# Repacking the pair interactions by quads of fields: 248 full units, two extra xt slots, new stack slots, and reordered plan and semaphore counts

A Trainium2 kernel in raw Bass, reviewed for correctness before it was run.

## The reference

~~~python
import numpy as np
import jax
import jax.numpy as jnp
def _softmax(x, axis=-1):
    return jax.nn.softmax(x, axis=axis)
def _gelu(x):
    return jax.nn.gelu(x, approximate=True)
def _silu(x):
    return jax.nn.silu(x)
def _sigmoid(x):
    return jax.nn.sigmoid(x)
def _layernorm(x, axis=-1, eps=1e-05):
    m = jnp.mean(x, axis=axis, keepdims=True)
    v = jnp.var(x, axis=axis, keepdims=True)
    return (x - m) / jnp.sqrt(v + eps)
def _scatter_add(tgt, idx, src, axis=0):
    return tgt.at[idx].add(src)
def _segment_sum(src, seg, n):
    return jax.ops.segment_sum(src, seg, n)
kernel_name = 'mk_dlrm_tower_d1_rec_r8_a5f555'
def setup_inputs(seed: int=0):
    np.random.seed(seed)
    _w = jnp.asarray
    def _rec_inputs():
        import jax
        import jax.numpy as jnp
        _tk = jax.random.key(seed)
        dense_ctx = jax.random.normal(jax.random.fold_in(_tk, 190), (2048, 16), jnp.float32)
        ids = jnp.stack([jax.random.randint(jax.random.fold_in(_tk, 200 + f), (2048,), 0, v, jnp.int32) for f, v in enumerate([1000, 125000, 1250, 12500, 12500, 1250, 1000, 1000, 12500, 12500, 125000, 12500, 125000, 12500, 1250, 1000, 1250, 1250, 12500, 1000, 12500, 1000, 1000, 1000, 1000, 1000, 1250, 1250, 1000, 1000, 1000, 1000])], axis=1)
        tbl_0 = 0.05 * jax.random.normal(jax.random.fold_in(_tk, 500 + 0), (1000, 64), jnp.float32)
        tbl_1 = 0.05 * jax.random.normal(jax.random.fold_in(_tk, 500 + 1), (125000, 64), jnp.float32)
        tbl_2 = 0.05 * jax.random.normal(jax.random.fold_in(_tk, 500 + 2), (1250, 64), jnp.float32)
        tbl_3 = 0.05 * jax.random.normal(jax.random.fold_in(_tk, 500 + 3), (12500, 64), jnp.float32)
        tbl_4 = 0.05 * jax.random.normal(jax.random.fold_in(_tk, 500 + 4), (12500, 64), jnp.float32)
        tbl_5 = 0.05 * jax.random.normal(jax.random.fold_in(_tk, 500 + 5), (1250, 64), jnp.float32)
        tbl_6 = 0.05 * jax.random.normal(jax.random.fold_in(_tk, 500 + 6), (1000, 64), jnp.float32)
        tbl_7 = 0.05 * jax.random.normal(jax.random.fold_in(_tk, 500 + 7), (1000, 64), jnp.float32)
        tbl_8 = 0.05 * jax.random.normal(jax.random.fold_in(_tk, 500 + 8), (12500, 64), jnp.float32)
        tbl_9 = 0.05 * jax.random.normal(jax.random.fold_in(_tk, 500 + 9), (12500, 64), jnp.float32)
        tbl_10 = 0.05 * jax.random.normal(jax.random.fold_in(_tk, 500 + 10), (125000, 64), jnp.float32)
        tbl_11 = 0.05 * jax.random.normal(jax.random.fold_in(_tk, 500 + 11), (12500, 64), jnp.float32)
        tbl_12 = 0.05 * jax.random.normal(jax.random.fold_in(_tk, 500 + 12), (125000, 64), jnp.float32)
        tbl_13 = 0.05 * jax.random.normal(jax.random.fold_in(_tk, 500 + 13), (12500, 64), jnp.float32)
        tbl_14 = 0.05 * jax.random.normal(jax.random.fold_in(_tk, 500 + 14), (1250, 64), jnp.float32)
        tbl_15 = 0.05 * jax.random.normal(jax.random.fold_in(_tk, 500 + 15), (1000, 64), jnp.float32)
        tbl_16 = 0.05 * jax.random.normal(jax.random.fold_in(_tk, 500 + 16), (1250, 64), jnp.float32)
        tbl_17 = 0.05 * jax.random.normal(jax.random.fold_in(_tk, 500 + 17), (1250, 64), jnp.float32)
        tbl_18 = 0.05 * jax.random.normal(jax.random.fold_in(_tk, 500 + 18), (12500, 64), jnp.float32)
        tbl_19 = 0.05 * jax.random.normal(jax.random.fold_in(_tk, 500 + 19), (1000, 64), jnp.float32)
        tbl_20 = 0.05 * jax.random.normal(jax.random.fold_in(_tk, 500 + 20), (12500, 64), jnp.float32)
        tbl_21 = 0.05 * jax.random.normal(jax.random.fold_in(_tk, 500 + 21), (1000, 64), jnp.float32)
        tbl_22 = 0.05 * jax.random.normal(jax.random.fold_in(_tk, 500 + 22), (1000, 64), jnp.float32)
        tbl_23 = 0.05 * jax.random.normal(jax.random.fold_in(_tk, 500 + 23), (1000, 64), jnp.float32)
        tbl_24 = 0.05 * jax.random.normal(jax.random.fold_in(_tk, 500 + 24), (1000, 64), jnp.float32)
        tbl_25 = 0.05 * jax.random.normal(jax.random.fold_in(_tk, 500 + 25), (1000, 64), jnp.float32)
        tbl_26 = 0.05 * jax.random.normal(jax.random.fold_in(_tk, 500 + 26), (1250, 64), jnp.float32)
        tbl_27 = 0.05 * jax.random.normal(jax.random.fold_in(_tk, 500 + 27), (1250, 64), jnp.float32)
        tbl_28 = 0.05 * jax.random.normal(jax.random.fold_in(_tk, 500 + 28), (1000, 64), jnp.float32)
        tbl_29 = 0.05 * jax.random.normal(jax.random.fold_in(_tk, 500 + 29), (1000, 64), jnp.float32)
        tbl_30 = 0.05 * jax.random.normal(jax.random.fold_in(_tk, 500 + 30), (1000, 64), jnp.float32)
        tbl_31 = 0.05 * jax.random.normal(jax.random.fold_in(_tk, 500 + 31), (1000, 64), jnp.float32)
        _rk = jax.random.fold_in(_tk, 7)
        W_top1 = 0.0428746 * jax.random.normal(jax.random.fold_in(_tk, 801), (544, 512), jnp.float32)
        W_top2 = 0.0441942 * jax.random.normal(jax.random.fold_in(_tk, 802), (512, 256), jnp.float32)
        W_top3 = 0.0625 * jax.random.normal(jax.random.fold_in(_tk, 803), (256, 1), jnp.float32)
        b_top1 = jnp.zeros((512,), jnp.float32)
        b_top2 = jnp.zeros((256,), jnp.float32)
        return (dense_ctx, ids, tbl_0, tbl_1, tbl_2, tbl_3, tbl_4, tbl_5, tbl_6, tbl_7, tbl_8, tbl_9, tbl_10, tbl_11, tbl_12, tbl_13, tbl_14, tbl_15, tbl_16, tbl_17, tbl_18, tbl_19, tbl_20, tbl_21, tbl_22, tbl_23, tbl_24, tbl_25, tbl_26, tbl_27, tbl_28, tbl_29, tbl_30, tbl_31, W_top1, b_top1, W_top2, b_top2, W_top3)
    dense_ctx, ids, tbl_0, tbl_1, tbl_2, tbl_3, tbl_4, tbl_5, tbl_6, tbl_7, tbl_8, tbl_9, tbl_10, tbl_11, tbl_12, tbl_13, tbl_14, tbl_15, tbl_16, tbl_17, tbl_18, tbl_19, tbl_20, tbl_21, tbl_22, tbl_23, tbl_24, tbl_25, tbl_26, tbl_27, tbl_28, tbl_29, tbl_30, tbl_31, W_top1, b_top1, W_top2, b_top2, W_top3 = _rec_inputs()
    def _L0_rec_setup():
        import jax, jax.numpy as jnp
        import numpy as np
        B, F, D = (512, 32, 64)
        II, JJ = np.triu_indices(F, k=1)
        P = II.shape[0]
        key = jax.random.key(seed)
        kx, kk = jax.random.split(key)
        x = jax.random.normal(kx, (B, F, D), dtype=jnp.float32)
        kernels = jax.random.normal(kk, (P, D, D), dtype=jnp.float32) * 0.001
        return {'x': x, 'kernels': kernels}
    _L0_rec_all = _L0_rec_setup()
    _L0_rec_in = {k: v for k, v in _L0_rec_all.items() if k in ('kernels',)}
    del _L0_rec_all
    return {'dense_ctx': dense_ctx, 'ids': ids, 'tbl_0': tbl_0, 'tbl_1': tbl_1, 'tbl_2': tbl_2, 'tbl_3': tbl_3, 'tbl_4': tbl_4, 'tbl_5': tbl_5, 'tbl_6': tbl_6, 'tbl_7': tbl_7, 'tbl_8': tbl_8, 'tbl_9': tbl_9, 'tbl_10': tbl_10, 'tbl_11': tbl_11, 'tbl_12': tbl_12, 'tbl_13': tbl_13, 'tbl_14': tbl_14, 'tbl_15': tbl_15, 'tbl_16': tbl_16, 'tbl_17': tbl_17, 'tbl_18': tbl_18, 'tbl_19': tbl_19, 'tbl_20': tbl_20, 'tbl_21': tbl_21, 'tbl_22': tbl_22, 'tbl_23': tbl_23, 'tbl_24': tbl_24, 'tbl_25': tbl_25, 'tbl_26': tbl_26, 'tbl_27': tbl_27, 'tbl_28': tbl_28, 'tbl_29': tbl_29, 'tbl_30': tbl_30, 'tbl_31': tbl_31, 'W_top1': W_top1, 'b_top1': b_top1, 'W_top2': W_top2, 'b_top2': b_top2, 'W_top3': W_top3, 'L0_rec_kernels': _L0_rec_in['kernels']}
def reference(dense_ctx, ids, tbl_0, tbl_1, tbl_2, tbl_3, tbl_4, tbl_5, tbl_6, tbl_7, tbl_8, tbl_9, tbl_10, tbl_11, tbl_12, tbl_13, tbl_14, tbl_15, tbl_16, tbl_17, tbl_18, tbl_19, tbl_20, tbl_21, tbl_22, tbl_23, tbl_24, tbl_25, tbl_26, tbl_27, tbl_28, tbl_29, tbl_30, tbl_31, W_top1, b_top1, W_top2, b_top2, W_top3, L0_rec_kernels):
    import jax
    import jax.numpy as jnp
    def _L0_rec_ref(x, kernels):
        import jax, jax.numpy as jnp
        import numpy as np
        B, F, D = (512, 32, 64)
        II, JJ = np.triu_indices(F, k=1)
        P = II.shape[0]
        z = jnp.sum(x, axis=-1)
        xi = x[:, II, :]
        xj = x[:, JJ, :]
        outer = jnp.einsum('bpd,pde,bpe->bp', xi, kernels, xj)
        return jnp.concatenate([z, outer], axis=1)
    e = jnp.stack([tbl_0[ids[:, 0]], tbl_1[ids[:, 1]], tbl_2[ids[:, 2]], tbl_3[ids[:, 3]], tbl_4[ids[:, 4]], tbl_5[ids[:, 5]], tbl_6[ids[:, 6]], tbl_7[ids[:, 7]], tbl_8[ids[:, 8]], tbl_9[ids[:, 9]], tbl_10[ids[:, 10]], tbl_11[ids[:, 11]], tbl_12[ids[:, 12]], tbl_13[ids[:, 13]], tbl_14[ids[:, 14]], tbl_15[ids[:, 15]], tbl_16[ids[:, 16]], tbl_17[ids[:, 17]], tbl_18[ids[:, 18]], tbl_19[ids[:, 19]], tbl_20[ids[:, 20]], tbl_21[ids[:, 21]], tbl_22[ids[:, 22]], tbl_23[ids[:, 23]], tbl_24[ids[:, 24]], tbl_25[ids[:, 25]], tbl_26[ids[:, 26]], tbl_27[ids[:, 27]], tbl_28[ids[:, 28]], tbl_29[ids[:, 29]], tbl_30[ids[:, 30]], tbl_31[ids[:, 31]]], axis=1)
    z = _L0_rec_ref(e, L0_rec_kernels)
    z = z.reshape(z.shape[0], -1)
    h = jnp.concatenate([z, dense_ctx], axis=1)
    h = jnp.maximum(h @ W_top1 + b_top1, 0.0)
    h = jnp.maximum(h @ W_top2 + b_top2, 0.0)
    y = h @ W_top3
    return y
_drawn_inputs = setup_inputs
def setup_inputs(seed=0):
    import zlib
    import numpy as np
    out = dict(_drawn_inputs(seed))
    spreads = {'b_top1': (0.0, 0.1), 'b_top2': (0.0, 0.1)}
    factors = {'L0_rec_kernels': 64.0}
    for name, (base, spread) in spreads.items():
        noise = np.random.default_rng([zlib.crc32(name.encode()), seed]).standard_normal(out[name].shape)
        drawn = base * np.exp(spread * noise) if base else spread * noise
        out[name] = jnp.asarray(drawn.astype(out[name].dtype))
    for name, factor in factors.items():
        out[name] = (out[name] * factor).astype(out[name].dtype)
    return out
~~~

## The kernel before

This version passed the check below.

~~~python
import concourse.bass as bass
from concourse import mybir
from contextlib import ExitStack, nullcontext
P = 128
BATCH, FIELDS, DIM = 2048, 32, 64
DENSE = 16
N1, N2 = 512, 256
COUPLES = FIELDS // 2
TILE = 512
TILES = BATCH // TILE
ROWSETS = TILE // P
GATHER_SLOTS = 4
Y_SLOTS = 2
X_BANKS = 3
PROD_SLOTS = 4
QUADS = 4
STACK_SLOTS = 4
UNITS_PER_CHUNK = 64
RAW_CHUNKS = 16
RAW_SLOTS = 4
RAW_EARLY = 8
RAW_LATE_SLOTS = 2
def interaction_units():
    units = []
    for i in range(FIELDS - 2, -1, -1):
        couples = list(range((i + 1) // 2 if i % 2 else i // 2, COUPLES))
        if i % 2 == 0:
            couples.reverse()
        units += [(i, m) for m in couples]
    for j in range(0, len(units), 2):
        if units[j][1] > units[j + 1][1]:
            units[j], units[j + 1] = units[j + 1], units[j]
    return units
def single(unit):
    return unit[0] == 2 * unit[1]
UNITS = interaction_units()
PAIRS = FIELDS * (FIELDS - 1) // 2
BLOCKS = 2 * len(UNITS)
CHUNKS = len(UNITS) // UNITS_PER_CHUNK
RAW_BLOCKS = BLOCKS // RAW_CHUNKS
def last_product(wanted):
    return max(u // 2 for u, unit in enumerate(UNITS) if wanted(*unit))
def last_of_step(i):
    return last_product(lambda a, _: a == i)
def last_of_couple(m):
    return last_product(lambda _, b: b == m)
def first_of_step(i):
    return min(u for u, unit in enumerate(UNITS) if unit[0] == i) // 2
N_PROD = len(UNITS) // 2
N_GROUPS = N_PROD // 2
GROUPS_PER_CHUNK = UNITS_PER_CHUNK // QUADS
FIELDS_AT = first_of_step(0)
AHEAD = 6
assert N_PROD % Y_SLOTS == 0 and N_PROD % PROD_SLOTS == 0 and (FIELDS + 1) % X_BANKS == 0
def plan():
    lows = {0: [FIELDS - STACK_SLOTS, FIELDS - STACK_SLOTS - 1]}
    def low_after(j, latest):
        return max(j, min(j + 1 + j % 2, latest))
    order = [("high", FIELDS - STACK_SLOTS), ("high", FIELDS - STACK_SLOTS - 1)]
    group = 0
    for j in range(N_PROD):
        if j == FIELDS_AT:
            order.append(("fields",))
        order.append(("product", j))
        if j % 2 == 0 and j // 2 < RAW_CHUNKS - RAW_EARLY:
            order.append(("split k", RAW_EARLY + j // 2))
        if j == FIELDS_AT + 1:
            order.append(("read fields",))
        order += [("low", f) for f in lows.pop(j, ())]
        for i in range(FIELDS - 2, 0, -1):
            if last_of_step(i) == j:
                f = i - STACK_SLOTS
                if f >= 0:
                    order.append(("high", f))
                    lows.setdefault(low_after(j, first_of_step(f) - 1), []).append(f)
                if 0 <= f - 1 < FIELDS - AHEAD:
                    order.append(("transpose", f - 1))
        if j % 2 == 1 and j >= 3:
            order.append(("sum", group))
            group += 1
        for n, step in enumerate((1, 2, 3, 4, 6)):
            if j == FIELDS_AT + step:
                order.append(("transpose", 2 * FIELDS - 1 - n))
                if n < STACK_SLOTS - 1:
                    order.append(("high", 2 * FIELDS - 1 - n))
                    lows.setdefault(low_after(j, N_PROD - 1), []).append(2 * FIELDS - 1 - n)
    order.append(("sum", group))
    order.append(("transpose", 2 * FIELDS - AHEAD))
    assert not lows
    return order
ORDER = plan()
def z_row(u):
    c, r = divmod(u, UNITS_PER_CHUNK)
    s, q = divmod(r, QUADS)
    return c, 32 * q + 2 * s
def field_row(f):
    s, q = divmod(f // 2, QUADS)
    return 32 * q + 2 * s + f % 2
DENSE_ROW = 2 * (COUPLES // QUADS)
EVACS = [*range(CHUNKS - 1), CHUNKS, CHUNKS - 1]
N_EVACS = len(EVACS)
J1, J2 = N1 // P, N2 // P
MLP_STEPS = [(layer, b, j) for layer, n in ((1, J1), (2, J2), (3, 1)) for b in range(2) for j in range(n)]
MLP = len(MLP_STEPS)
MLP_PASSES = TILES // 2
def mlp_at(layer, b, j):
    return MLP_STEPS.index((layer, b, j))
def tower_program(nc, dense_t, ids, tables, pair_k, w1, b1, w2, b2, w3, sums, out):
    f32, f32r, i32 = mybir.dt.float32, mybir.dt.float32r, mybir.dt.int32
    ACT = mybir.ActivationFunctionType
    ALU = mybir.AluOpType
    with ExitStack() as ctx:
        def sb(name, shape, dt):
            return ctx.enter_context(nc.sbuf_tensor(name, shape, dt))
        def bank(name, shape):
            return ctx.enter_context(nc.psum_tensor(name, shape, f32))
        def sem(name):
            return ctx.enter_context(nc.semaphore(name))
        k_split = sb("k_split", [P, BLOCKS, DIM], f32r)
        x_hi = sb("x_hi", [P, STACK_SLOTS, TILE], f32r)
        x_lo = sb("x_lo", [P, STACK_SLOTS, TILE], f32r)
        xt = sb("xt", [P, COUPLES, TILE], f32)
        prod = sb("prod", [P, PROD_SLOTS, 2 * TILE], f32)
        rows = sb("rows", [P, GATHER_SLOTS, ROWSETS, 2, DIM], f32)
        twice = sb("twice", [P, 2, ROWSETS, 2, DIM], f32)
        sums_sb = sb("sums_sb", [P, TILE], f32)
        ids_now = sb("ids_now", [P, ROWSETS * FIELDS], i32)
        ones_strip = sb("ones_strip", [P, 62], f32)
        ident = sb("ident", [P, P], f32)
        b1_sb = sb("b1_sb", [P, J1], f32)
        b2_sb = sb("b2_sb", [P, J2], f32)
        w3_sb = sb("w3_sb", [P, J2], f32)
        xt_flat = xt[:, :, :].rearrange("p m b -> p (m b)")
        raw_cols = RAW_BLOCKS * DIM
        raw = [xt_flat[0:DIM, r * raw_cols:(r + 1) * raw_cols].rearrange("p (k e) -> p k e", e=DIM)
               for r in range(RAW_SLOTS)]
        prod_flat = prod[:, :, :].rearrange("p s b -> p (s b)").rearrange("p (s b) -> p s b", b=TILE)
        rows_flat = rows[:, :, :, :, :].rearrange("p s c h d -> p (s c h d)").rearrange(
            "p (s b) -> p s b", b=TILE)
        w1_sb = xt[:, COUPLES - CHUNKS - 1:COUPLES, :]
        w2_sb = twice[:, :, :, :, :].rearrange("p h c a d -> p (h c a d)").rearrange("p (k n) -> p k n", k=J1)
        h_in_first = COUPLES - 2 * (CHUNKS + 1)
        h_in = [xt[:, h_in_first:h_in_first + CHUNKS + 1, :], prod_flat[:, 0:CHUNKS + 1, :]]
        h1 = [xt[:, J2:J2 + J1, :], rows_flat]
        h2 = [xt[:, 0:J2, :], prod_flat[:, CHUNKS + 1:CHUNKS + 1 + J2, :]]
        y_sb = [prod_flat[0:1, CHUNKS + 1 + J2, :], sums_sb[0:1, :]]
        y_banks = [bank(f"y{i}", [P, 2, TILE]) for i in range(Y_SLOTS)]
        acc = bank("acc", [P, TILE])
        x_banks = [bank(f"x{i}", [P, TILE]) for i in range(X_BANKS)]
        mlp_bank = [y_banks[b // 2][:, b % 2, :] for b in range(2 * Y_SLOTS)] + \
            [x[:] for x in x_banks] + [acc[:]]
        ids_loaded = sem("ids_loaded")
        ident_zeroed = sem("ident_zeroed")
        strip_zeroed = sem("strip_zeroed")
        consts_made = sem("consts_made")
        raw_loaded = [sem(f"raw_loaded{r}") for r in range(RAW_SLOTS)]
        k_high = sem("k_high")
        k_ready = sem("k_ready")
        pool_passed = sem("pool_passed")
        act_passed = sem("act_passed")
        gathered = [sem(f"gathered{s}") for s in range(GATHER_SLOTS)]
        doubled = sem("doubled")
        transposed = sem("transposed")
        xt_copied = sem("xt_copied")
        high_made = sem("high_made")
        x_free = sem("x_free")
        y_full = sem("y_full")
        y_free = sem("y_free")
        summed = sem("summed")
        fields_summed = sem("fields_summed")
        acc_read = sem("acc_read")
        stored = sem("stored")
        small_loaded = sem("small_loaded")
        weights_loaded = sem("weights_loaded")
        h_loaded = [sem(f"h_loaded{b}") for b in range(2)]
        mlp_done = sem("mlp_done")
        mlp_read = sem("mlp_read")
        out_stored = [sem(f"out_stored{b}") for b in range(2)]
        block = ctx.enter_context(nc.Block())
        def before(t, n):
            return (t + 1) * n
        ROWS_IN = COUPLES // GATHER_SLOTS * ROWSETS * 2 * 16
        def raw_slot(r):
            if r < RAW_EARLY:
                return r % RAW_SLOTS, r // RAW_SLOTS
            s = (r - RAW_EARLY) % RAW_LATE_SLOTS
            return s, RAW_EARLY // RAW_SLOTS + (r - RAW_EARLY) // RAW_LATE_SLOTS
        def nth(f):
            return FIELDS - 1 - f
        X_USES = FIELDS + 1
        def in_tile(t, f):
            return (t, f) if f < FIELDS else (t + 1, f - FIELDS)
        def guard(engine, t, f):
            return engine.If(t < TILES - 1) if f >= FIELDS else nullcontext()
        @block.gpsimd
        def _(pool):
            pool.memset(ident[:], 0.0).then_inc(ident_zeroed, 1)
            pool.wait_ge(ident_zeroed, 1)
            pool.affine_select(out=ident[:], in_=ident[:], compare_op=ALU.not_equal, fill=1.0, base=0,
                               pattern=[[-1, P]], channel_multiplier=1).then_inc(consts_made, 1)
            with pool.Fori(0, TILES) as t:
                pool.dma_start(ids_now[:], ids[:, bass.ds(t, 1), :].rearrange("p o n -> p (o n)")
                               ).then_inc(ids_loaded, 16)
                pool.wait_ge(ids_loaded, 16 * (t + 1))
                pool.sem_inc(pool_passed, 1)
                for k in range(COUPLES):
                    m, s = COUPLES - 1 - k, k % GATHER_SLOTS
                    pool.wait_ge(doubled, before(t, FIELDS) + 2 * (k - GATHER_SLOTS) + 2)
                    pool.sem_inc(pool_passed, 1)
                    for h in (1, 0):
                        for c in range(ROWSETS):
                            f = 2 * m + h
                            pool.indirect_dma_start(
                                out=rows[:, s, c, h, :], out_offset=None, in_=tables[f],
                                in_offset=bass.IndirectOffsetOnAxis(
                                    ap=ids_now[:, c * FIELDS + f:c * FIELDS + f + 1], axis=0)
                            ).then_inc(gathered[s], 16)
                for s in range(GATHER_SLOTS):
                    pool.wait_ge(gathered[s], before(t, ROWS_IN))
                    pool.sem_inc(pool_passed, 1)
        @block.sync
        def _(sp):
            for r in range(RAW_CHUNKS):
                s, used = raw_slot(r)
                if used:
                    sp.wait_ge(k_ready, max(q for q in range(r) if raw_slot(q)[0] == s) + 1)
                sp.dma_start(raw[s],
                             pair_k[:, r * raw_cols:(r + 1) * raw_cols].rearrange("p (k e) -> p k e", e=DIM)
                             ).then_inc(raw_loaded[s], 16)
            sp.dma_start(b1_sb[:], b1).then_inc(small_loaded, 16)
            sp.dma_start(b2_sb[:], b2).then_inc(small_loaded, 16)
            sp.dma_start(w3_sb[:], w3).then_inc(small_loaded, 16)
            def store_sums(t, n):
                if EVACS[n] == CHUNKS:
                    sp.wait_ge(x_free, X_USES * (t + 1))
                else:
                    sp.wait_ge(acc_read, before(t, CHUNKS) + EVACS[n] + 1)
                sp.dma_start(sums[EVACS[n], :, bass.ds(t * TILE, TILE)], sums_sb[:]).then_inc(stored, 16)
            with sp.Fori(0, TILES - 1) as t:
                for n in range(N_EVACS):
                    store_sums(t, n)
            t = TILES - 1
            for n in range(N_EVACS - 1):
                store_sums(t, n)
            sp.wait_ge(transposed, TILES * FIELDS)
            sp.dma_start(w2_sb, w2).then_inc(weights_loaded, 16)
            sp.wait_ge(y_free, before(t, N_PROD) + last_of_couple(COUPLES - CHUNKS - 1) + 1)
            sp.dma_start(w1_sb, w1).then_inc(weights_loaded, 16)
            def load_h(n, b):
                cols = bass.ds(n * TILE, TILE)
                lo, hi = DENSE_ROW, DENSE_ROW + DENSE
                sp.dma_start(h_in[b][:, 0:CHUNKS, :], sums[0:CHUNKS, :, cols].rearrange("c p b -> p c b")
                             ).then_inc(h_loaded[b], 16)
                sp.dma_start(h_in[b][0:lo, CHUNKS, :], sums[CHUNKS, 0:lo, cols]).then_inc(h_loaded[b], 16)
                sp.dma_start(h_in[b][lo:hi, CHUNKS, :], dense_t[:, cols]).then_inc(h_loaded[b], 16)
                sp.dma_start(h_in[b][hi:P, CHUNKS, :], sums[CHUNKS, hi:P, cols]).then_inc(h_loaded[b], 16)
            sp.wait_ge(y_free, before(t, N_PROD) + last_of_couple(h_in_first) + 1)
            sp.wait_ge(stored, 16 * (N_EVACS + 1))
            load_h(0, 0)
            store_sums(t, N_EVACS - 1)
            sp.wait_ge(summed, before(t, N_GROUPS) + N_GROUPS)
            sp.wait_ge(stored, 16 * (TILES * N_EVACS + 1))
            load_h(1, 1)
            with sp.Fori(1, MLP_PASSES) as i:
                for b in range(2):
                    sp.wait_ge(mlp_done, i * MLP + mlp_at(1, b, J1 - 1) + 1)
                    load_h(2 * i + b, b)
        @block.scalar
        def _(act):
            act.sem_inc(acc_read, CHUNKS)
            act.sem_inc(stored, 16)
            act.sem_inc(doubled, FIELDS)
            act.sem_inc(mlp_read, MLP)
            for b in range(2):
                act.sem_inc(out_stored[b], 16)
            def double(t, f):
                k, s = nth(f) // 2, nth(f) // 2 % GATHER_SLOTS
                act.wait_ge(gathered[s], ROWS_IN * t + (k // GATHER_SLOTS + 1) * (ROWSETS * 32))
                nc.scalar.copy(twice[:, f % 2, :, :, :],
                               rows[:, s, :, f % 2:f % 2 + 1, :].to_broadcast([P, ROWSETS, 2, DIM])
                               ).then_inc(doubled, 1)
            def copy_field(t, f):
                act.wait_ge(transposed, FIELDS * t + nth(f) + 1)
                act.wait_ge(y_free, before(t, N_PROD) - N_PROD + last_of_couple(f // 2) + 1)
                part = slice(DIM * (f % 2), DIM * (f % 2) + DIM)
                nc.scalar.copy(xt[part, f // 2, :], x_banks[nth(f) % X_BANKS][part, :]).then_inc(xt_copied, 1)
            def make_high(t, f):
                if f == FIELDS - 1 - STACK_SLOTS:
                    act.wait_ge(x_free, X_USES * t + 1)
                elif f < FIELDS - STACK_SLOTS:
                    act.wait_ge(y_full, before(t, N_PROD) + last_of_step(f + STACK_SLOTS) + 1)
                else:
                    act.wait_ge(y_full, before(t, N_PROD) - N_PROD
                                + last_of_step(f + STACK_SLOTS - FIELDS) + 1)
                nc.scalar.copy(x_hi[:, f % STACK_SLOTS, :], x_banks[nth(f) % X_BANKS][:]
                               ).then_inc(high_made, 1)
            def k_high_part(r):
                s, used = raw_slot(r)
                act.wait_ge(raw_loaded[s], 16 * (used + 1))
                nc.scalar.copy(k_split[0:DIM, r * RAW_BLOCKS:(r + 1) * RAW_BLOCKS, :], raw[s]
                               ).then_inc(k_high, 1)
            for r in range(RAW_EARLY):
                k_high_part(r)
            double(0, FIELDS - 1)
            double(0, FIELDS - 2)
            act.wait_ge(k_ready, RAW_EARLY)
            for f in range(FIELDS - 1, FIELDS - 1 - AHEAD, -1):
                copy_field(0, f)
                double(0, f - 2)
                if f > FIELDS - STACK_SLOTS:
                    make_high(0, f)
            with act.Fori(0, TILES) as t:
                for what in ORDER:
                    if what[0] == "transpose":
                        f = what[1]
                        with guard(act, t, f):
                            copy_field(*in_tile(t, f))
                        with guard(act, t, f if f >= 2 else FIELDS):
                            double(*in_tile(t, f - 2 if f >= 2 else f - 2 + 2 * FIELDS))
                    elif what[0] == "split k":
                        with act.If(t < 1):
                            k_high_part(what[1])
                            if what[1] == RAW_CHUNKS - 1:
                                act.wait_ge(k_ready, RAW_CHUNKS)
                                act.sem_inc(act_passed, 1)
                    elif what[0] == "high":
                        with guard(act, t, what[1]):
                            make_high(*in_tile(t, what[1]))
                    elif what[0] == "sum" and what[1] % GROUPS_PER_CHUNK == GROUPS_PER_CHUNK - 1:
                        act.wait_ge(summed, before(t, N_GROUPS) + what[1] + 1)
                        n = EVACS.index(what[1] // GROUPS_PER_CHUNK)
                        act.wait_ge(stored, 16 * (t * N_EVACS + n + 1))
                        nc.scalar.copy(sums_sb[:], acc[:]).then_inc(acc_read, 1)
            act.wait_ge(y_free, before(TILES - 1, N_PROD) + N_PROD)
            act.wait_ge(summed, before(TILES - 1, N_GROUPS) + N_GROUPS)
            act.wait_ge(stored, 16 * (TILES * N_EVACS + 1))
            act.wait_ge(small_loaded, 48)
            with act.Fori(0, MLP_PASSES) as i:
                for n, (layer, b, j) in enumerate(MLP_STEPS):
                    act.wait_ge(mlp_done, before(i, MLP) + n + 1)
                    src = mlp_bank[n % 8]
                    if layer == 1:
                        nc.scalar.activation(h1[b][:, j, :], src, ACT.Relu, bias=b1_sb[:, j:j + 1]
                                             ).then_inc(mlp_read, 1)
                    elif layer == 2:
                        nc.scalar.activation(h2[b][:, j, :], src, ACT.Relu, bias=b2_sb[:, j:j + 1]
                                             ).then_inc(mlp_read, 1)
                    else:
                        act.wait_ge(out_stored[b], 16 * (i + 1))
                        nc.scalar.copy(y_sb[b], src[0:1, :]).then_inc(mlp_read, 1)
                        act.wait_ge(mlp_read, before(i, MLP) + n + 1)
                        act.dma_start(out[0:1, bass.ds((2 * i + b) * TILE, TILE)], y_sb[b]
                                      ).then_inc(out_stored[b], 16)
            for b in range(2):
                act.wait_ge(out_stored[b], 16 * (MLP_PASSES + 1))
        @block.vector
        def _(dve):
            dve.memset(ones_strip[:], 0.0).then_inc(strip_zeroed, 1)
            dve.wait_ge(strip_zeroed, 1)
            dve.memset(ones_strip[0:DIM, 30:31], 1.0).then_inc(consts_made, 1)
            dve.memset(ones_strip[DIM:P, 31:32], 1.0).then_inc(consts_made, 1)
            dve.sem_inc(y_free, N_PROD)
            def k_low_part(r):
                blocks = slice(r * RAW_BLOCKS, (r + 1) * RAW_BLOCKS)
                dve.wait_ge(k_high, r + 1)
                nc.vector.tensor_tensor(k_split[DIM:P, blocks, :], raw[raw_slot(r)[0]],
                                        k_split[0:DIM, blocks, :], ALU.subtract).then_inc(k_ready, 1)
            for r in range(RAW_EARLY):
                k_low_part(r)
            def make_low(t, f):
                x = x_banks[nth(f) % X_BANKS]
                dve.wait_ge(xt_copied, FIELDS * t + nth(f) + 1)
                dve.wait_ge(high_made, FIELDS * t + nth(f) + 1)
                nc.vector.tensor_tensor(x_lo[:, f % STACK_SLOTS, :], x[:], x_hi[:, f % STACK_SLOTS, :],
                                        ALU.subtract).then_inc(x_free, 1)
            def multiply(t, j):
                dve.wait_ge(y_full, before(t, N_PROD) + j + 1)
                dve.wait_ge(summed, before(t, N_GROUPS) + (j - PROD_SLOTS) // 2 + 1)
                m0, m1 = UNITS[2 * j][1], UNITS[2 * j + 1][1]
                x = xt[:, m0:m0 + 2, :] if m1 > m0 else xt[:, m0:m0 + 1, :].to_broadcast([P, 2, TILE])
                nc.vector.tensor_tensor(prod[:, j % PROD_SLOTS, :].rearrange("p (a b) -> p a b", a=2),
                                        y_banks[j % Y_SLOTS][:, :, :], x, ALU.mult).then_inc(y_free, 1)
            def read_fields(t):
                dve.wait_ge(fields_summed, t + 1)
                dve.wait_ge(stored, 16 * (t * N_EVACS + CHUNKS))
                nc.vector.tensor_copy(sums_sb[:], x_banks[FIELDS % X_BANKS][:]).then_inc(x_free, 1)
            for f in range(FIELDS - 1, FIELDS - STACK_SLOTS, -1):
                make_low(0, f)
            with dve.Fori(0, TILES) as t:
                for what in ORDER:
                    if what[0] == "product":
                        multiply(t, what[1])
                    elif what[0] == "read fields":
                        read_fields(t)
                    elif what[0] == "split k":
                        with dve.If(t < 1):
                            k_low_part(what[1])
                    elif what[0] == "low":
                        with guard(dve, t, what[1]):
                            make_low(*in_tile(t, what[1]))
        @block.tensor
        def _(pe):
            pe.sem_inc(y_full, N_PROD)
            pe.sem_inc(summed, N_GROUPS)
            pe.sem_inc(mlp_done, MLP)
            pe.wait_ge(consts_made, 3)
            def transpose_field(t, f):
                pe.wait_ge(doubled, before(t, FIELDS) + nth(f) + 1)
                if not isinstance(t, int) or nth(f) >= X_BANKS:
                    pe.wait_ge(x_free, X_USES * t + nth(f) - X_BANKS + 1)
                for c in range(ROWSETS):
                    last = nc.tensor.transpose(x_banks[nth(f) % X_BANKS][:, P * c:P * c + P],
                                               twice[:, f % 2, c, :, :].rearrange("p a d -> p (a d)"), ident[:])
                last.then_inc(transposed, 1)
            def multiply_units(t, j):
                y = y_banks[j % Y_SLOTS]
                pe.wait_ge(y_free, before(t, N_PROD) + j - Y_SLOTS + 1)
                for a in range(2):
                    u = 2 * j + a
                    i = UNITS[u][0]
                    if j == first_of_step(i):
                        pe.wait_ge(x_free, X_USES * t + nth(i) + 1)
                    if 2 * u % RAW_BLOCKS == 0:
                        pe.wait_ge(k_ready, 2 * u // RAW_BLOCKS + 1)
                    k_unit = k_split[:, 2 * u:2 * u + 2, :].rearrange("p a e -> p (a e)")
                    for x, first in ((x_hi, True), (x_lo, False)):
                        last = nc.tensor.matmul(y[:, a, :], k_unit, x[:, i % STACK_SLOTS, :],
                                                start=first, stop=not first)
                last.then_inc(y_full, 1)
            def sum_group(t, g):
                c, s = divmod(g, GROUPS_PER_CHUNK)
                if s == 0:
                    pe.wait_ge(acc_read, before(t, CHUNKS) + c)
                pe.wait_ge(y_free, before(t, N_PROD) + 2 * g + 2)
                for q in range(QUADS):
                    last = nc.tensor.matmul(
                        acc[32 * q:32 * q + 32, :], ones_strip[:, 30 - 2 * s:62 - 2 * s],
                        prod[:, (2 * g + q // 2) % PROD_SLOTS, (q % 2) * TILE:(q % 2 + 1) * TILE],
                        start=s == 0, stop=s == GROUPS_PER_CHUNK - 1)
                last.then_inc(summed, 1)
            def sum_fields(t):
                pe.wait_ge(x_free, X_USES * t + nth(0) + 1)
                for s in range(COUPLES // QUADS):
                    for q in range(QUADS):
                        last = nc.tensor.matmul(x_banks[FIELDS % X_BANKS][32 * q:32 * q + 32, :],
                                                ones_strip[:, 30 - 2 * s:62 - 2 * s],
                                                xt[:, QUADS * s + q, :],
                                                start=s == 0, stop=s == COUPLES // QUADS - 1)
                last.then_inc(fields_summed, 1)
            for f in range(FIELDS - 1, FIELDS - 1 - AHEAD, -1):
                transpose_field(0, f)
            with pe.Fori(0, TILES) as t:
                for what in ORDER:
                    if what[0] == "transpose":
                        with guard(pe, t, what[1]):
                            transpose_field(*in_tile(t, what[1]))
                    elif what[0] == "product":
                        multiply_units(t, what[1])
                    elif what[0] == "sum":
                        sum_group(t, what[1])
                    elif what[0] == "fields":
                        sum_fields(t)
            pe.wait_ge(y_free, before(TILES - 1, N_PROD) + N_PROD)
            pe.wait_ge(weights_loaded, 32)
            pe.wait_ge(small_loaded, 48)
            with pe.Fori(0, MLP_PASSES) as i:
                for n, (layer, b, j) in enumerate(MLP_STEPS):
                    if layer == 1 and j == 0:
                        pe.wait_ge(h_loaded[b], 64 * (i + 1))
                    elif layer == 2 and j == 0:
                        pe.wait_ge(mlp_read, before(i, MLP) + mlp_at(1, b, J1 - 1) + 1)
                    elif layer == 3:
                        pe.wait_ge(mlp_read, before(i, MLP) + mlp_at(2, b, J2 - 1) + 1)
                    if n == 7:
                        pe.wait_ge(acc_read, before(TILES - 1, CHUNKS) + CHUNKS)
                    held = n - 8 if n >= 8 else max(x for x in range(MLP) if x % 8 == n) - MLP
                    pe.wait_ge(mlp_read, before(i, MLP) + held + 1)
                    w, x, k = ((w1_sb, h_in, CHUNKS + 1), (w2_sb, h1, J1), (None, h2, J2))[layer - 1]
                    dst = mlp_bank[n % 8] if layer < 3 else mlp_bank[n % 8][0:1, :]
                    for c in range(k):
                        lhs = w3_sb[:, c:c + 1] if layer == 3 else w[:, c, j * P:(j + 1) * P]
                        last = nc.tensor.matmul(dst, lhs, x[b][:, c, :], start=c == 0, stop=c == k - 1)
                    last.then_inc(mlp_done, 1)
def kernel(**inputs):
    import numpy as np
    import concourse.bacc as bacc
    from concourse.bass_utils import run_bass_kernel_spmd
    f32 = mybir.dt.float32
    nc = bacc.Bacc("TRN2", target_bir_lowering=False, num_devices=1)
    arrays = {}
    def dram_in(name, a):
        a = np.ascontiguousarray(a)
        arrays[name] = a
        return nc.dram_tensor(name, a.shape, mybir.dt.from_np(a.dtype), kind="ExternalInput").ap()
    ids = np.asarray(inputs["ids"]).reshape(TILES, ROWSETS, P, FIELDS).transpose(2, 0, 1, 3)
    ids = ids.reshape(P, TILES, ROWSETS * FIELDS)
    index = {}
    for i in range(FIELDS):
        for j in range(i + 1, FIELDS):
            index[(i, j)] = len(index)
    pair_k = np.asarray(inputs["L0_rec_kernels"])
    k = np.zeros((DIM, BLOCKS, DIM), pair_k.dtype)
    w_top1 = np.asarray(inputs["W_top1"])
    w1 = np.zeros((CHUNKS + 1, P, N1), w_top1.dtype)
    for u, (i, m) in enumerate(UNITS):
        c, row = z_row(u)
        for h in ((1,) if single((i, m)) else (0, 1)):
            k[:, 2 * u + h] = pair_k[index[(i, 2 * m + h)]]
            w1[c, row + h] = w_top1[FIELDS + index[(i, 2 * m + h)]]
    for f in range(FIELDS):
        w1[CHUNKS, field_row(f)] = w_top1[f]
    w1[CHUNKS, DENSE_ROW:DENSE_ROW + DENSE] = w_top1[FIELDS + PAIRS:]
    args = [
        dram_in("dense_t", np.asarray(inputs["dense_ctx"]).T),
        dram_in("ids", ids),
        [dram_in(f"tbl_{f}", np.asarray(inputs[f"tbl_{f}"])) for f in range(FIELDS)],
        dram_in("pair_k", k.reshape(DIM, BLOCKS * DIM)),
        dram_in("w1", w1.transpose(1, 0, 2)),
        dram_in("b1", np.asarray(inputs["b_top1"]).reshape(J1, P).T),
        dram_in("w2", np.asarray(inputs["W_top2"]).reshape(J1, P, N2).transpose(1, 0, 2)),
        dram_in("b2", np.asarray(inputs["b_top2"]).reshape(J2, P).T),
        dram_in("w3", np.asarray(inputs["W_top3"]).reshape(J2, P).T),
        nc.dram_tensor("sums", (CHUNKS + 1, P, BATCH), f32).ap(),
        nc.dram_tensor("out", (1, BATCH), f32, kind="ExternalOutput").ap(),
    ]
    tower_program(nc, *args)
    r = run_bass_kernel_spmd(nc, [arrays], core_ids=[0])
    return r.results[0]["out"].reshape(BATCH, 1)
~~~

## The change

The change removes the half-empty units that each even field used to need. Fields are grouped in fours, and the six pairs inside a quad are covered by three units. Two of these multiply against extra `xt` slots holding fields (a, d) and (b, d), with transposed kernels where the order of a pair is reversed. Units fall from 256 to 248 and products per tile from 128 to 124, and field 31 no longer needs a high/low split. Stack slots, the plan and the semaphore counts are rewritten to match, and SBUF use stays the same.

~~~diff
--- before.py
+++ after.py
@@ -5,8 +5,9 @@
 BATCH, FIELDS, DIM = 2048, 32, 64
 DENSE = 16
 N1, N2 = 512, 256
 COUPLES = FIELDS // 2
+FIELD_QUADS = FIELDS // 4
 TILE = 512
 TILES = BATCH // TILE
 ROWSETS = TILE // P
 GATHER_SLOTS = 4
@@ -21,43 +22,59 @@
 RAW_EARLY = 8
 RAW_LATE_SLOTS = 2
 def interaction_units():
     units = []
-    for i in range(FIELDS - 2, -1, -1):
-        couples = list(range((i + 1) // 2 if i % 2 else i // 2, COUPLES))
-        if i % 2 == 0:
-            couples.reverse()
-        units += [(i, m) for m in couples]
+    for quad in range(FIELD_QUADS - 1, -1, -1):
+        a, b, c, d = range(4 * quad, 4 * quad + 4)
+        above = range(COUPLES - 1, 2 * quad + 1, -1)
+        units += [(i, m) for i in (d, c, b) for m in above]
+        units += [(b, COUPLES), (c, COUPLES + 1)]
+        units += [(a, m) for m in (*above, 2 * quad + 1)]
     for j in range(0, len(units), 2):
         if units[j][1] > units[j + 1][1]:
             units[j], units[j + 1] = units[j + 1], units[j]
     return units
-def single(unit):
-    return unit[0] == 2 * unit[1]
+def couple_fields(i, m):
+    first = 4 * (i // 4)
+    if m == COUPLES:
+        return first, first + 3
+    if m == COUPLES + 1:
+        return first + 1, first + 3
+    return 2 * m, 2 * m + 1
 UNITS = interaction_units()
 PAIRS = FIELDS * (FIELDS - 1) // 2
 BLOCKS = 2 * len(UNITS)
-CHUNKS = len(UNITS) // UNITS_PER_CHUNK
+CHUNKS = -(-len(UNITS) // UNITS_PER_CHUNK)
 RAW_BLOCKS = BLOCKS // RAW_CHUNKS
 def last_product(wanted):
     return max(u // 2 for u, unit in enumerate(UNITS) if wanted(*unit))
 def last_of_step(i):
     return last_product(lambda a, _: a == i)
 def last_of_couple(m):
-    return last_product(lambda _, b: b == m)
+    return last_product(lambda a, b: b == m or b >= COUPLES and a // 4 == m // 2)
+def last_of_quad(quad):
+    return last_product(lambda a, b: a // 4 == quad and b >= COUPLES)
 def first_of_step(i):
     return min(u for u, unit in enumerate(UNITS) if unit[0] == i) // 2
+def stack_slot(f):
+    return STACK_SLOTS - 1 if f == 0 else (FIELDS - 2 - f) % STACK_SLOTS
+def slot_before(f):
+    g = f + 1
+    while g % FIELDS == FIELDS - 1 or stack_slot(g % FIELDS) != stack_slot(f):
+        g += 1
+    return g if g < FIELDS else g - 2 * FIELDS
 N_PROD = len(UNITS) // 2
 N_GROUPS = N_PROD // 2
 GROUPS_PER_CHUNK = UNITS_PER_CHUNK // QUADS
 FIELDS_AT = first_of_step(0)
 AHEAD = 6
 assert N_PROD % Y_SLOTS == 0 and N_PROD % PROD_SLOTS == 0 and (FIELDS + 1) % X_BANKS == 0
 def plan():
-    lows = {0: [FIELDS - STACK_SLOTS, FIELDS - STACK_SLOTS - 1]}
+    first = FIELDS - 1 - STACK_SLOTS
+    lows = {0: [first]}
     def low_after(j, latest):
         return max(j, min(j + 1 + j % 2, latest))
-    order = [("high", FIELDS - STACK_SLOTS), ("high", FIELDS - STACK_SLOTS - 1)]
+    order = [("high", first)]
     group = 0
     for j in range(N_PROD):
         if j == FIELDS_AT:
             order.append(("fields",))
@@ -68,23 +85,28 @@
             order.append(("read fields",))
         order += [("low", f) for f in lows.pop(j, ())]
         for i in range(FIELDS - 2, 0, -1):
             if last_of_step(i) == j:
-                f = i - STACK_SLOTS
-                if f >= 0:
-                    order.append(("high", f))
-                    lows.setdefault(low_after(j, first_of_step(f) - 1), []).append(f)
-                if 0 <= f - 1 < FIELDS - AHEAD:
-                    order.append(("transpose", f - 1))
+                for f in range(first - 1, -1, -1):
+                    if slot_before(f) == i:
+                        order.append(("high", f))
+                        lows.setdefault(low_after(j, first_of_step(f) - 1), []).append(f)
+                if i - 5 >= 0:
+                    order.append(("transpose", i - 5))
+                if i % 4 == 3:
+                    order.append(("extra", i // 4))
         if j % 2 == 1 and j >= 3:
             order.append(("sum", group))
             group += 1
         for n, step in enumerate((1, 2, 3, 4, 6)):
             if j == FIELDS_AT + step:
-                order.append(("transpose", 2 * FIELDS - 1 - n))
-                if n < STACK_SLOTS - 1:
-                    order.append(("high", 2 * FIELDS - 1 - n))
-                    lows.setdefault(low_after(j, N_PROD - 1), []).append(2 * FIELDS - 1 - n)
+                f = 2 * FIELDS - 1 - n
+                order.append(("transpose", f))
+                if 1 <= n < STACK_SLOTS:
+                    order.append(("high", f))
+                    lows.setdefault(low_after(j, N_PROD - 1), []).append(f)
+                if n == 3:
+                    order.append(("extra", 2 * FIELD_QUADS - 1))
     order.append(("sum", group))
     order.append(("transpose", 2 * FIELDS - AHEAD))
     assert not lows
     return order
@@ -95,8 +117,10 @@
     return c, 32 * q + 2 * s
 def field_row(f):
     s, q = divmod(f // 2, QUADS)
     return 32 * q + 2 * s + f % 2
+def ends_chunk(g):
+    return g % GROUPS_PER_CHUNK == GROUPS_PER_CHUNK - 1 or g == N_GROUPS - 1
 DENSE_ROW = 2 * (COUPLES // QUADS)
 EVACS = [*range(CHUNKS - 1), CHUNKS, CHUNKS - 1]
 N_EVACS = len(EVACS)
 J1, J2 = N1 // P, N2 // P
@@ -118,9 +142,9 @@
             return ctx.enter_context(nc.semaphore(name))
         k_split = sb("k_split", [P, BLOCKS, DIM], f32r)
         x_hi = sb("x_hi", [P, STACK_SLOTS, TILE], f32r)
         x_lo = sb("x_lo", [P, STACK_SLOTS, TILE], f32r)
-        xt = sb("xt", [P, COUPLES, TILE], f32)
+        xt = sb("xt", [P, COUPLES + 2, TILE], f32)
         prod = sb("prod", [P, PROD_SLOTS, 2 * TILE], f32)
         rows = sb("rows", [P, GATHER_SLOTS, ROWSETS, 2, DIM], f32)
         twice = sb("twice", [P, 2, ROWSETS, 2, DIM], f32)
         sums_sb = sb("sums_sb", [P, TILE], f32)
@@ -162,8 +186,9 @@
         doubled = sem("doubled")
         transposed = sem("transposed")
         xt_copied = sem("xt_copied")
         high_made = sem("high_made")
+        extra_made = sem("extra_made")
         x_free = sem("x_free")
         y_full = sem("y_full")
         y_free = sem("y_free")
         summed = sem("summed")
@@ -186,9 +211,11 @@
             s = (r - RAW_EARLY) % RAW_LATE_SLOTS
             return s, RAW_EARLY // RAW_SLOTS + (r - RAW_EARLY) // RAW_LATE_SLOTS
         def nth(f):
             return FIELDS - 1 - f
-        X_USES = FIELDS + 1
+        X_USES = FIELDS
+        def freed(t, f):
+            return X_USES * t + nth(f)
         def in_tile(t, f):
             return (t, f) if f < FIELDS else (t + 1, f - FIELDS)
         def guard(engine, t, f):
             return engine.If(t < TILES - 1) if f >= FIELDS else nullcontext()
@@ -284,17 +311,22 @@
                 act.wait_ge(y_free, before(t, N_PROD) - N_PROD + last_of_couple(f // 2) + 1)
                 part = slice(DIM * (f % 2), DIM * (f % 2) + DIM)
                 nc.scalar.copy(xt[part, f // 2, :], x_banks[nth(f) % X_BANKS][part, :]).then_inc(xt_copied, 1)
             def make_high(t, f):
-                if f == FIELDS - 1 - STACK_SLOTS:
-                    act.wait_ge(x_free, X_USES * t + 1)
-                elif f < FIELDS - STACK_SLOTS:
-                    act.wait_ge(y_full, before(t, N_PROD) + last_of_step(f + STACK_SLOTS) + 1)
-                else:
-                    act.wait_ge(y_full, before(t, N_PROD) - N_PROD
-                                + last_of_step(f + STACK_SLOTS - FIELDS) + 1)
-                nc.scalar.copy(x_hi[:, f % STACK_SLOTS, :], x_banks[nth(f) % X_BANKS][:]
+                g = slot_before(f)
+                act.wait_ge(y_full, before(t, N_PROD) + (last_of_step(g) if g >= 0 else
+                                                         last_of_step(g + FIELDS) - N_PROD) + 1)
+                nc.scalar.copy(x_hi[:, stack_slot(f), :], x_banks[nth(f) % X_BANKS][:]
                                ).then_inc(high_made, 1)
+            def make_extra(t, quad):
+                last = last_of_quad(quad + 1) if quad < FIELD_QUADS - 1 else last_of_quad(0) - N_PROD
+                act.wait_ge(y_free, before(t, N_PROD) + last + 1)
+                act.wait_ge(xt_copied, FIELDS * t + nth(4 * quad) + 1)
+                nc.scalar.copy(xt[0:DIM, COUPLES, :], xt[0:DIM, 2 * quad, :]).then_inc(extra_made, 1)
+                nc.scalar.copy(xt[0:DIM, COUPLES + 1, :], xt[DIM:P, 2 * quad, :]).then_inc(extra_made, 1)
+                nc.scalar.copy(xt[DIM:P, COUPLES:COUPLES + 2, :],
+                               xt[DIM:P, 2 * quad + 1:2 * quad + 2, :].to_broadcast([DIM, 2, TILE])
+                               ).then_inc(extra_made, 1)
             def k_high_part(r):
                 s, used = raw_slot(r)
                 act.wait_ge(raw_loaded[s], 16 * (used + 1))
                 nc.scalar.copy(k_split[0:DIM, r * RAW_BLOCKS:(r + 1) * RAW_BLOCKS, :], raw[s]
@@ -306,10 +338,12 @@
             act.wait_ge(k_ready, RAW_EARLY)
             for f in range(FIELDS - 1, FIELDS - 1 - AHEAD, -1):
                 copy_field(0, f)
                 double(0, f - 2)
-                if f > FIELDS - STACK_SLOTS:
+                if FIELDS - 1 > f >= FIELDS - STACK_SLOTS:
                     make_high(0, f)
+                if f == FIELDS - STACK_SLOTS:
+                    make_extra(0, FIELD_QUADS - 1)
             with act.Fori(0, TILES) as t:
                 for what in ORDER:
                     if what[0] == "transpose":
                         f = what[1]
@@ -322,12 +356,16 @@
                             k_high_part(what[1])
                             if what[1] == RAW_CHUNKS - 1:
                                 act.wait_ge(k_ready, RAW_CHUNKS)
                                 act.sem_inc(act_passed, 1)
+                    elif what[0] == "extra":
+                        with guard(act, t, 4 * what[1]):
+                            make_extra(*((t, what[1]) if what[1] < FIELD_QUADS else
+                                         (t + 1, what[1] - FIELD_QUADS)))
                     elif what[0] == "high":
                         with guard(act, t, what[1]):
                             make_high(*in_tile(t, what[1]))
-                    elif what[0] == "sum" and what[1] % GROUPS_PER_CHUNK == GROUPS_PER_CHUNK - 1:
+                    elif what[0] == "sum" and ends_chunk(what[1]):
                         act.wait_ge(summed, before(t, N_GROUPS) + what[1] + 1)
                         n = EVACS.index(what[1] // GROUPS_PER_CHUNK)
                         act.wait_ge(stored, 16 * (t * N_EVACS + n + 1))
                         nc.scalar.copy(sums_sb[:], acc[:]).then_inc(acc_read, 1)
@@ -369,23 +407,26 @@
                 k_low_part(r)
             def make_low(t, f):
                 x = x_banks[nth(f) % X_BANKS]
                 dve.wait_ge(xt_copied, FIELDS * t + nth(f) + 1)
-                dve.wait_ge(high_made, FIELDS * t + nth(f) + 1)
-                nc.vector.tensor_tensor(x_lo[:, f % STACK_SLOTS, :], x[:], x_hi[:, f % STACK_SLOTS, :],
+                dve.wait_ge(high_made, (FIELDS - 1) * t + nth(f))
+                nc.vector.tensor_tensor(x_lo[:, stack_slot(f), :], x[:], x_hi[:, stack_slot(f), :],
                                         ALU.subtract).then_inc(x_free, 1)
             def multiply(t, j):
                 dve.wait_ge(y_full, before(t, N_PROD) + j + 1)
                 dve.wait_ge(summed, before(t, N_GROUPS) + (j - PROD_SLOTS) // 2 + 1)
+                for a, m in UNITS[2 * j:2 * j + 2]:
+                    if m >= COUPLES:
+                        dve.wait_ge(extra_made, 3 * (FIELD_QUADS * t + FIELD_QUADS - a // 4))
                 m0, m1 = UNITS[2 * j][1], UNITS[2 * j + 1][1]
-                x = xt[:, m0:m0 + 2, :] if m1 > m0 else xt[:, m0:m0 + 1, :].to_broadcast([P, 2, TILE])
+                x = xt[:, m0:m1 + 1:m1 - m0, :] if m1 > m0 else xt[:, m0:m0 + 1, :].to_broadcast([P, 2, TILE])
                 nc.vector.tensor_tensor(prod[:, j % PROD_SLOTS, :].rearrange("p (a b) -> p a b", a=2),
                                         y_banks[j % Y_SLOTS][:, :, :], x, ALU.mult).then_inc(y_free, 1)
             def read_fields(t):
                 dve.wait_ge(fields_summed, t + 1)
                 dve.wait_ge(stored, 16 * (t * N_EVACS + CHUNKS))
                 nc.vector.tensor_copy(sums_sb[:], x_banks[FIELDS % X_BANKS][:]).then_inc(x_free, 1)
-            for f in range(FIELDS - 1, FIELDS - STACK_SLOTS, -1):
+            for f in range(FIELDS - 2, FIELDS - 1 - STACK_SLOTS, -1):
                 make_low(0, f)
             with dve.Fori(0, TILES) as t:
                 for what in ORDER:
                     if what[0] == "product":
@@ -405,10 +446,12 @@
             pe.sem_inc(mlp_done, MLP)
             pe.wait_ge(consts_made, 3)
             def transpose_field(t, f):
                 pe.wait_ge(doubled, before(t, FIELDS) + nth(f) + 1)
-                if not isinstance(t, int) or nth(f) >= X_BANKS:
-                    pe.wait_ge(x_free, X_USES * t + nth(f) - X_BANKS + 1)
+                if nth(f) == X_BANKS:
+                    pe.wait_ge(xt_copied, FIELDS * t + 1)
+                elif not isinstance(t, int) or nth(f) > X_BANKS:
+                    pe.wait_ge(x_free, X_USES * t + nth(f) - X_BANKS + (nth(f) < X_BANKS))
                 for c in range(ROWSETS):
                     last = nc.tensor.transpose(x_banks[nth(f) % X_BANKS][:, P * c:P * c + P],
                                                twice[:, f % 2, c, :, :].rearrange("p a d -> p (a d)"), ident[:])
                 last.then_inc(transposed, 1)
@@ -418,14 +461,14 @@
                 for a in range(2):
                     u = 2 * j + a
                     i = UNITS[u][0]
                     if j == first_of_step(i):
-                        pe.wait_ge(x_free, X_USES * t + nth(i) + 1)
-                    if 2 * u % RAW_BLOCKS == 0:
-                        pe.wait_ge(k_ready, 2 * u // RAW_BLOCKS + 1)
+                        pe.wait_ge(x_free, freed(t, i))
+                    if u == 0 or (2 * u + 1) // RAW_BLOCKS > (2 * u - 1) // RAW_BLOCKS:
+                        pe.wait_ge(k_ready, (2 * u + 1) // RAW_BLOCKS + 1)
                     k_unit = k_split[:, 2 * u:2 * u + 2, :].rearrange("p a e -> p (a e)")
                     for x, first in ((x_hi, True), (x_lo, False)):
-                        last = nc.tensor.matmul(y[:, a, :], k_unit, x[:, i % STACK_SLOTS, :],
+                        last = nc.tensor.matmul(y[:, a, :], k_unit, x[:, stack_slot(i), :],
                                                 start=first, stop=not first)
                 last.then_inc(y_full, 1)
             def sum_group(t, g):
                 c, s = divmod(g, GROUPS_PER_CHUNK)
@@ -435,12 +478,12 @@
                 for q in range(QUADS):
                     last = nc.tensor.matmul(
                         acc[32 * q:32 * q + 32, :], ones_strip[:, 30 - 2 * s:62 - 2 * s],
                         prod[:, (2 * g + q // 2) % PROD_SLOTS, (q % 2) * TILE:(q % 2 + 1) * TILE],
-                        start=s == 0, stop=s == GROUPS_PER_CHUNK - 1)
+                        start=s == 0, stop=ends_chunk(g))
                 last.then_inc(summed, 1)
             def sum_fields(t):
-                pe.wait_ge(x_free, X_USES * t + nth(0) + 1)
+                pe.wait_ge(x_free, freed(t, 0))
                 for s in range(COUPLES // QUADS):
                     for q in range(QUADS):
                         last = nc.tensor.matmul(x_banks[FIELDS % X_BANKS][32 * q:32 * q + 32, :],
                                                 ones_strip[:, 30 - 2 * s:62 - 2 * s],
@@ -503,11 +546,12 @@
     w_top1 = np.asarray(inputs["W_top1"])
     w1 = np.zeros((CHUNKS + 1, P, N1), w_top1.dtype)
     for u, (i, m) in enumerate(UNITS):
         c, row = z_row(u)
-        for h in ((1,) if single((i, m)) else (0, 1)):
-            k[:, 2 * u + h] = pair_k[index[(i, 2 * m + h)]]
-            w1[c, row + h] = w_top1[FIELDS + index[(i, 2 * m + h)]]
+        for h, f in enumerate(couple_fields(i, m)):
+            pair = index[(min(i, f), max(i, f))]
+            k[:, 2 * u + h] = pair_k[pair] if i < f else pair_k[pair].T
+            w1[c, row + h] = w_top1[FIELDS + pair]
     for f in range(FIELDS):
         w1[CHUNKS, field_row(f)] = w_top1[f]
     w1[CHUNKS, DENSE_ROW:DENSE_ROW + DENSE] = w_top1[FIELDS + PAIRS:]
     args = [
~~~

## The check

The check is the build for the chip, then a run in the instruction-level simulator with its race detector on. The run must end, and the outputs must be finite and agree with the reference within bounds. The ways it can end:

A. it passes
B. a data race: two accesses to the same memory (SBUF, PSUM or DRAM) that nothing orders, a PSUM bank conflict among them
C. a semaphore race: a wait that different increments can meet, or an increment or clear that is not ordered with a wait and can change what the wait sees
D. deadlock or hang: instructions wait on each other for ever, whether the build finds the cycle, the simulator stops, or the run times out
E. NaN or inf turns up in an output or on the way
F. wrong values: finite, but they differ from the reference by more than the check allows
G. a read of memory that was never written or still holds another tile's data, or an access out of bounds
H. the build refuses the kernel: no space, an operand or instruction that the hardware rules do not allow, or a check of the builder such as low-precision accumulation
I. the chip stops the program with an error

## The review, before the run

**Unit list.** Quad q has 59−8q units, 248 in total: 496 blocks, `N_PROD`=124, `N_GROUPS`=62, `RAW_BLOCKS`=31. All six pairs inside a quad appear once, and `pair_k[pair].T` is right when i > f. The last chunk has 14 groups; `ends_chunk` closes it, and its unused rows are zero in `w1`. Safe.

**SBUF.** `k_split` shrinks by 4096 bytes per partition and `xt` grows by 4096, so the total is unchanged. The late raw slots end at column 3967 (couples 0 to 7). Field 15 is copied only after split 15, which waits for `k_ready`. Safe.

**Extra slots.** `make_extra` waits on `y_free` for the previous quad's last reader and on `xt_copied` for its sources. `multiply` waits for `3 * (FIELD_QUADS * t + FIELD_QUADS - a // 4)`, against three increments per quad. `last_of_couple` includes the extra readers. Safe.

**Strided operand.** `xt[:, m0:m1 + 1:m1 - m0, :]` picks exactly two slots, because each pair is sorted by m. Small builder risk only.

**x_free across tiles.** There are 31 lows plus one fields read, so `X_USES`=32. The waits for next-tile fields 31, 30 and 29 come to 32t−2, 32t−1 and 32t (t the tile being loaded), the right previous users of banks 0, 1 and 2. Field 28 waits on `xt_copied`. Safe, provided fields are handled in strictly descending order.

**Order of fields in `plan()`: least trust.** The counts `transposed`, `xt_copied`, `high_made` and `x_free` assume descending fields. `plan()` emits `("transpose", i - 5)` and the matching high when `last_of_step(i) == j`, so steps must finish in descending order. Step c now has a late unit, `(c, COUPLES + 1)`, after b's last one.

- Quad 7 has three units, so quad 6 starts at u=3.
- Unit (25,16) is u=9, so step 25 ends at product 4.
- (26,17) and (24,15) share product 5 and are swapped, so step 26 ends at product 5.
- Quads 4 and 2 have the same odd start. In quads 5, 3 and 1, b and c end in the same product and the descending loop restores the order.

The plan therefore reads: product 4, high 21, transpose 20, product 5, low 21, high 22, transpose 21. Product 6 is followed by transpose 19, product 7 by low 22.

Consequences in tile 0:

1. ACT runs `make_high(0, 21)` before `copy_field(0, 21)`. Its only wait is `y_full` ≥ 124+5. `make_high` has no wait on `transposed`; it relies on the earlier `copy_field`. It reads bank nth(21)%3 = 1, which still holds field 24.
2. PE writes bank 1 in transpose 21 after product 5. It waits for `doubled` ≥ 43 and `x_free` ≥ 7 (low 24). Product 5 waits for multiply 3 and low 24. None of these depends on ACT's high 21, so the PSUM read and the PE write are unordered.
3. Low 21 becomes the ninth `x_free` increment, where low 22 was expected. Transpose 19 waits for 9 and overwrites bank 0 before DVE's low 22 has read field 22.
4. Product 9, the first of step 22, waits for `x_free` ≥ 9, which low 21 has already met. It reads `x_lo` slot 0, which low 22, issued by DVE after multiply 7, writes.

**Deadlock.** `copy_field(0, 20)` waits for `transposed` ≥ 12, which PE reaches after product 5 and transpose 21 without ACT's help. Low 21 needs `high_made` ≥ 10, which high 22 supplies. The engines keep moving past this point, so the conflict is reached. Step 22 would also compute wrong values, but the race detector sees the accesses before any output comparison.

Products 0 to 3 were traced on every engine and are consistently ordered.

Chances: A 4%, B 84%, C 2%, D 3%, E 0.5%, F 4%, G 0.5%, H 1.5%, I 0.5%.

Forecast: B

## The result

The version failed with a data race.

~~~text
PsumBankConflict: PSUM bank conflict (core 0): Activation READ(x1) and the earlier DVE READ(x1) both use PSUM bank 6, partitions 0-31, and nothing orders them: the earlier instruction is DVE instruction #24 and engine Activation is only synchronized with DVE instructions through #21. Two engines may not access one 2048-byte PSUM bank within the same 32-partition quadrant at the same time, reads included and whether or not their bytes overlap (here partitions 0-127 on DVE and 0-127 on Activation): the bank is one single-ported RAM per partition and the hardware does not arbitrate. On trn2 the NEFF runs to completion and NRT reports TRAINIUM_NC_ERROR_TYPE_PSUM_COLLISION (NRT_EXEC_COMPLETED_WITH_ERR, code 1004), a colliding read can return corrupted data and a colliding Activation or DVE write is mostly dropped; measured for every pairing of a PE write, an Activation read or write and a DVE read or write in one block, clean across quadrants and across banks. Order the two with a semaphore wait, or put them on different banks. (neuron-cc's scheduler fences such pairs, in a pass concourse does not run; Tile serializes the accesses to each PSUM bank.)
Prior Instruction I-1614 : DVE TensorTensor wait:S[high_made]>=R[DVE_tmp_1611] out=[dt.float32r@x_lo_set+1024:[[2048, 128], [1, 512]]] in=[dt.float32@x1_set:[[512, 128], [1, 512]], dt.float32r@x_hi_set+1024:[[2048, 128], [1, 512]]] op=AluOpType.subtract  update:S[x_free]++1
Current Instruction I-817 : ACT TensorCopy wait:S[y_full]>=R[Activation_tmp_813] out=[dt.float32r@x_hi_set+512:[[2048, 128], [1, 512]]] in=[dt.float32@x1_set:[[512, 128], [1, 512]]]  update:S[high_made]++1
~~~

## The repair

A later version passed the same check. Against the failing version:

~~~diff
--- before.py
+++ after.py
@@ -85,12 +85,16 @@
             order.append(("read fields",))
         order += [("low", f) for f in lows.pop(j, ())]
         for i in range(FIELDS - 2, 0, -1):
-            if last_of_step(i) == j:
+            if max(map(last_of_step, range(i, FIELDS - 1))) == j:
                 for f in range(first - 1, -1, -1):
                     if slot_before(f) == i:
                         order.append(("high", f))
                         lows.setdefault(low_after(j, first_of_step(f) - 1), []).append(f)
                 if i - 5 >= 0:
+                    for pending in lows.values():
+                        if i - 5 + X_BANKS in pending:
+                            pending.remove(i - 5 + X_BANKS)
+                            order.append(("low", i - 5 + X_BANKS))
                     order.append(("transpose", i - 5))
                 if i % 4 == 3:
                     order.append(("extra", i // 4))
~~~

## Which parts matter

Each of these was run through the same check:

- only the part of the repair at lines 88 to 88 (from `if last_of_step(i) == j:`) of the failing version: deadlocked ("DeadlockException: Deadlock detected! / simulate(): machine quiescent with 13 timeline(s) still parked — deadlock: /   core 0 I-1662: parked on SemWait { wait: SyncWait { sync_type: semaphore, id: 122, ant_name: Some("y_full"), wait_mode: sem_ge_reg, wait_value: None, wait_reg: Some("DVE_tmp_1658") }, receive_overhead_ns: 11 }")
- only the part of the repair at lines 94 to 94 (from `order.append(("transpose", i - 5))`) of the failing version: failed with a data race, as before

## Why

**The fault** is in `plan()`. The trigger `if last_of_step(i) == j:` emits `("high", f)` for the field with `slot_before(f) == i`, normally f = i − 4, and `("transpose", i - 5)`. Field f is therefore transposed when step f+5 ends and split when step f+4 ends. This relies on those steps ending in descending order.

The new unit list breaks that order. `units += [(b, COUPLES), (c, COUPLES + 1)]` gives step c a unit after b's last one. In quad 6, (25,16) is u=9, so step 25 ends in product 4. (26,17) and (24,15) share product 5, so step 26 ends there. Leaving out the k split, the plan reads product 4, high 21, transpose 20, product 5, low 21, high 22, transpose 21. High 21 precedes the transpose that fills its bank.

**The message, counted out in tile 0.**
- The ACT output `x_hi_set+512` is stack slot 1 and its input is `x1`. Field 21 has slot (30−21)%4 = 1 and bank 10%3 = 1.
- The DVE output `x_lo_set+1024` is slot 2, also from `x1`. Field 24 fits.
- Counting DVE datapath instructions from 1: three memsets, eight early k splits, and lows 30, 29 and 28 make 14. Product 0, split 8 and low 27 follow, then product 1 and lows 26 and 25. Product 2 is #21, then come split 9 and product 3. Low 24 is #24.
- `make_high(0, 21)` waits only for `y_full` ≥ 124+4+1 = 129, which is product 4. On PE, product 4 waits for `y_free` ≥ 127, which is multiply 2, DVE #21. That is the "through #21" of the message.

The missing order normally comes from `copy_field(0, 21)`. It waits for transpose 21, which waits for `x_free` ≥ 7, reached by low 24. In this plan that copy comes after high 21, so two engines may read bank 6 together. High 21 also has no guarantee that the bank holds field 21.

**The repair.** `max(map(last_of_step, range(i, FIELDS - 1))) == j` is a running maximum. It cannot fall as i falls, and within one j the loop runs i downwards. Entries therefore come in descending order, and transpose f always precedes high f. Steps 26 and 25 now both fire at product 5, giving high 22, transpose 21, high 21, transpose 20.

**Alone, this line deadlocked.** Low 22 and low 21 are both set for product 7, while transpose 19 is emitted at product 6.
- PE code order: product 6, transpose 19, product 7.
- DVE code order: multiply 7, then low 22.
- Transpose 19 waits for `x_free` ≥ 9, which low 22 must supply. Multiply 7, ahead of low 22, waits on `y_full` for product 7, which stands behind transpose 19.

The printed parked wait is on `y_full` with a DVE register, and only `multiply` makes DVE wait on `y_full`. The second part of the repair takes the pending low of field i−5+3, the previous user of the bank, and emits it before the transpose. Low 22 then lands between products 6 and 7.

**The second part alone still races.** At product 4 it looks for low 23, which is already emitted, so high 21 keeps its early place. Both parts are needed. Together they correct the order itself rather than silence the check, and the whole version passed.

The extra `xt` slots, the strided operand, the transposed kernels and the shorter last chunk are untouched by the repair.

**Not settled:** whether other pairs, such as high 21 against PE's transpose 21, would also have been reported, and how far the values would have been off. The part run printed only "as before", so its pair is not confirmed.

## On a chip

It could do harm on a chip: the Trainium skill's PSUM page says two engines reading one bank and quadrant at once raise `PSUM_COLLISION` (status 1004) and mostly get wrong data. By the code, high 21 may also copy the bank before field 21 has been transposed into it. Whether the two reads overlap in time on a real run is not shown.

## The review in hindsight

The forecast was right, and so was the cause. The deciding step was working out where each step ends: "so step 25 ends at product 4" and step 26 at product 5. Writing out the plan from that showed `make_high(0, 21)` ahead of `copy_field(0, 21)`, with `y_full` ≥ 124+5 as its only wait.

What it did not name is the pair the tool reported. It set ACT's read against PE's transpose write ("the PSUM read and the PE write are unordered"), which the code does leave unordered, while the tool stopped on ACT's read against DVE's read in low 24. The review used low 24 as a condition for transpose 21 and product 5 on PE and did not ask whether ACT was ordered after it. Following `y_full` ≥ 129 back to product 4, and from there to `y_free` ≥ 127, shows ACT ordered only through multiply 2, before low 24. "Products 0 to 3 were traced on every engine and are consistently ordered" is not contradicted: low 24, listed right after product 3, is half of the reported pair, but the other half, high 21, comes after product 4, and the repair leaves the plan up to product 3 unchanged.

## What to carry to other kernels

When a work list is reordered, check every schedule that is keyed on "the last use of step i": it may rely on steps ending in descending order, and one late unit can invert it. Where a consumer has no wait of its own on its producer and leans on an earlier instruction in the same stream, write out the generated order around the first irregular group and confirm that the earlier instruction still comes first. Treat two reads of one PSUM bank within the same 32-partition quadrant from different engines as a pair that needs ordering. After moving entries to restore order, check again for cycles: here the ordering line alone deadlocked until the low that frees the bank was emitted ahead of the transpose.
